# Double-buffering the Vector engine's half of the adjacency column sums and respacing the first- and third-layer epilogue steps across the streamed chunks

A Trainium2 kernel in raw Bass, reviewed for correctness before it was run.

## The reference

~~~python
import numpy as np
import jax
import jax.numpy as jnp
def _softmax(x, axis=-1):
    return jax.nn.softmax(x, axis=axis)
def _gelu(x):
    return jax.nn.gelu(x, approximate=True)
def _silu(x):
    return jax.nn.silu(x)
def _sigmoid(x):
    return jax.nn.sigmoid(x)
def _layernorm(x, axis=-1, eps=1e-5):
    m = jnp.mean(x, axis=axis, keepdims=True)
    v = jnp.var(x, axis=axis, keepdims=True)
    return (x - m) / jnp.sqrt(v + eps)
def _scatter_add(tgt, idx, src, axis=0):
    return tgt.at[idx].add(src)
def _segment_sum(src, seg, n):
    return jax.ops.segment_sum(src, seg, n)
kernel_name = 'mk_adj_resnorm_d4_adj_64_d46c98'
def setup_inputs(seed: int = 0):
    np.random.seed(seed)
    _w = jnp.asarray
    def _rec_inputs():
        import jax
        import jax.numpy as jnp
        _gk = jax.random.key(seed)
        x = -0.000929 + 1 * jax.random.normal(jax.random.fold_in(_gk, 1), (3327, 64), jnp.float32)
        _w = (1.0 + jnp.arange(3327, dtype=jnp.float32)) ** -0.5
        _w = _w / _w.mean()
        _pij = jnp.clip(0.00961827 * _w[:, None] * _w[None, :], 0.0, 1.0)
        _a = jax.random.uniform(jax.random.fold_in(_gk, 2), (3327, 3327)) < _pij
        _a = jnp.logical_or(_a, jnp.eye(3327, dtype=bool))
        _af = _a.astype(jnp.float32)
        _af = _af * jax.random.uniform(jax.random.fold_in(_gk, 3), (3327, 3327), jnp.float32, 0.05, 1)
        adj = _af
        return x, adj
    x, adj = _rec_inputs()
    def _L0_gnn_setup():
        import jax, jax.numpy as jnp
        import numpy as np
        N = 16384
        F_IN = 64
        F_OUT = 64
        key = jax.random.key(seed)
        k1, k2, k3 = jax.random.split(key, 3)
        features = jax.random.normal(k1, (N, F_IN), dtype=jnp.float32)
        adj = jax.random.uniform(k2, (N, N), dtype=jnp.float32)
        W = jax.random.normal(k3, (F_OUT, 2 * F_IN), dtype=jnp.float32)
        return {'features': features, 'adj': adj, 'W': W}
    _L0_gnn_all = _L0_gnn_setup()
    _L0_gnn_in = {k: v for k, v in _L0_gnn_all.items() if k in ('W', )}
    del _L0_gnn_all
    def _L1_gnn_setup():
        import jax, jax.numpy as jnp
        import numpy as np
        CURV = 1.0
        MIN_NORM = 1e-15
        TANH_CLIP = 1.0 - 1e-05
        def _mobius_add(x, y, c):
            x2 = jnp.sum(x * x, axis=-1, keepdims=True)
            y2 = jnp.sum(y * y, axis=-1, keepdims=True)
            xy = jnp.sum(x * y, axis=-1, keepdims=True)
            num = (1.0 + 2.0 * c * xy + c * y2) * x + (1.0 - c * x2) * y
            den = 1.0 + 2.0 * c * xy + c ** 2 * x2 * y2
            return num / jnp.maximum(den, MIN_NORM)
        def _logmap(x, y, c):
            sub = _mobius_add(-x, y, c)
            sub_norm = jnp.maximum(jnp.linalg.norm(sub, axis=-1, keepdims=True), MIN_NORM)
            x2 = jnp.sum(x * x, axis=-1, keepdims=True)
            lam_x = 2.0 / jnp.maximum(1.0 - c * x2, MIN_NORM)
            sqrt_c = jnp.sqrt(c)
            arg = jnp.clip(sqrt_c * sub_norm, 0.0, TANH_CLIP)
            return 2.0 / (sqrt_c * lam_x) * jnp.arctanh(arg) * sub / sub_norm
        def _expmap(x, v, c):
            v_norm = jnp.maximum(jnp.linalg.norm(v, axis=-1, keepdims=True), MIN_NORM)
            x2 = jnp.sum(x * x, axis=-1, keepdims=True)
            lam_x = 2.0 / jnp.maximum(1.0 - c * x2, MIN_NORM)
            sqrt_c = jnp.sqrt(c)
            second = jnp.tanh(sqrt_c * lam_x * v_norm / 2.0) * v / (sqrt_c * v_norm)
            return _mobius_add(x, second, c)
        key = jax.random.key(seed)
        k1, k2, k3 = jax.random.split(key, 3)
        N, C_IN, C_OUT = (1536, 64, 64)
        x = jax.random.normal(k1, (N, C_IN), dtype=jnp.float32) * 0.03
        adj = (jax.random.uniform(k2, (N, N)) < 0.02).astype(jnp.float32)
        bound = 1.0 / np.sqrt(C_IN)
        weight = jax.random.uniform(k3, (C_IN, C_OUT), dtype=jnp.float32, minval=-bound, maxval=bound)
        bias = jnp.zeros((C_OUT,), dtype=jnp.float32)
        return {'x': x, 'adj': adj, 'weight': weight, 'bias': bias}
    _L1_gnn_all = _L1_gnn_setup()
    _L1_gnn_in = {k: v for k, v in _L1_gnn_all.items() if k in ('weight', 'bias', )}
    del _L1_gnn_all
    def _L2_gnn_setup():
        import jax, jax.numpy as jnp
        import numpy as np
        N, D_IN, D_OUT = (16384, 64, 64)
        AVG_DEG = 32.0
        L2_EPS = 1e-12
        key = jax.random.key(seed)
        kx, ka, kw, kb = jax.random.split(key, 4)
        X = jax.random.normal(kx, (N, D_IN), dtype=jnp.float32)
        adj = (jax.random.uniform(ka, (N, N)) < AVG_DEG / N).astype(jnp.float32)
        bound = 1.0 / np.sqrt(2 * D_IN)
        W = jax.random.uniform(kw, (2 * D_IN, D_OUT), dtype=jnp.float32, minval=-bound, maxval=bound)
        b = jax.random.uniform(kb, (D_OUT,), dtype=jnp.float32, minval=-bound, maxval=bound)
        return {'X': X, 'adj': adj, 'W': W, 'b': b}
    _L2_gnn_all = _L2_gnn_setup()
    _L2_gnn_in = {k: v for k, v in _L2_gnn_all.items() if k in ('W', 'b', )}
    del _L2_gnn_all
    def _L3_gnn_setup():
        import jax, jax.numpy as jnp
        import numpy as np
        N, D_IN, D_OUT = (8192, 64, 64)
        MAX_NEIGH = 100
        DECAY = 0.5
        key = jax.random.key(seed)
        k1, k2, k3, k4 = jax.random.split(key, 4)
        stdv = 1.0 / np.sqrt(D_OUT)
        inputs = {'input': jax.random.normal(k1, (N, D_IN), dtype=jnp.float32), 'adj': jax.random.randint(k2, (N, N), 0, 2).astype(jnp.float32), 'weight': jax.random.uniform(k3, (D_IN, D_OUT), minval=-stdv, maxval=stdv, dtype=jnp.float32), 'bias': jax.random.uniform(k4, (D_OUT,), minval=-stdv, maxval=stdv, dtype=jnp.float32)}
        return inputs
    _L3_gnn_all = _L3_gnn_setup()
    _L3_gnn_in = {k: v for k, v in _L3_gnn_all.items() if k in ('weight', 'bias', )}
    del _L3_gnn_all
    return {
        "x": x,
        "adj": adj,
        "L0_gnn_W": _L0_gnn_in["W"],
        "L1_gnn_weight": _L1_gnn_in["weight"],
        "L1_gnn_bias": _L1_gnn_in["bias"],
        "L2_gnn_W": _L2_gnn_in["W"],
        "L2_gnn_b": _L2_gnn_in["b"],
        "L3_gnn_weight": _L3_gnn_in["weight"],
        "L3_gnn_bias": _L3_gnn_in["bias"],
    }
def reference(x, adj, L0_gnn_W, L1_gnn_weight, L1_gnn_bias, L2_gnn_W, L2_gnn_b, L3_gnn_weight, L3_gnn_bias):
    import jax
    import jax.numpy as jnp
    def _L0_gnn_ref(features, adj, W):
        import jax, jax.numpy as jnp
        import numpy as np
        N = 16384
        F_IN = 64
        F_OUT = 64
        neigh = jnp.matmul(adj, features)
        deg = jnp.sum(adj, axis=1, keepdims=True) + 1.0
        neigh = neigh / deg
        data = jnp.concatenate([features, neigh], axis=-1)
        return jnp.matmul(data, W.T)
    def _L1_gnn_ref(x, adj, weight, bias):
        import jax, jax.numpy as jnp
        import numpy as np
        CURV = 1.0
        MIN_NORM = 1e-15
        TANH_CLIP = 1.0 - 1e-05
        def _mobius_add(x, y, c):
            x2 = jnp.sum(x * x, axis=-1, keepdims=True)
            y2 = jnp.sum(y * y, axis=-1, keepdims=True)
            xy = jnp.sum(x * y, axis=-1, keepdims=True)
            num = (1.0 + 2.0 * c * xy + c * y2) * x + (1.0 - c * x2) * y
            den = 1.0 + 2.0 * c * xy + c ** 2 * x2 * y2
            return num / jnp.maximum(den, MIN_NORM)
        def _logmap(x, y, c):
            sub = _mobius_add(-x, y, c)
            sub_norm = jnp.maximum(jnp.linalg.norm(sub, axis=-1, keepdims=True), MIN_NORM)
            x2 = jnp.sum(x * x, axis=-1, keepdims=True)
            lam_x = 2.0 / jnp.maximum(1.0 - c * x2, MIN_NORM)
            sqrt_c = jnp.sqrt(c)
            arg = jnp.clip(sqrt_c * sub_norm, 0.0, TANH_CLIP)
            return 2.0 / (sqrt_c * lam_x) * jnp.arctanh(arg) * sub / sub_norm
        def _expmap(x, v, c):
            v_norm = jnp.maximum(jnp.linalg.norm(v, axis=-1, keepdims=True), MIN_NORM)
            x2 = jnp.sum(x * x, axis=-1, keepdims=True)
            lam_x = 2.0 / jnp.maximum(1.0 - c * x2, MIN_NORM)
            sqrt_c = jnp.sqrt(c)
            second = jnp.tanh(sqrt_c * lam_x * v_norm / 2.0) * v / (sqrt_c * v_norm)
            return _mobius_add(x, second, c)
        c = CURV
        deg = jnp.maximum(adj.sum(axis=1, keepdims=True), 1e-08)
        w = adj / deg
        log_ij = _logmap(x[:, None, :], x[None, :, :], c)
        agg = jnp.einsum('ij,ijc->ic', w, log_ij)
        transformed = agg @ weight + bias
        origin = jnp.zeros_like(transformed)
        return _expmap(origin, transformed, c)
    def _L2_gnn_ref(X, adj, W, b):
        import jax, jax.numpy as jnp
        import numpy as np
        N, D_IN, D_OUT = (16384, 64, 64)
        AVG_DEG = 32.0
        L2_EPS = 1e-12
        deg = jnp.clip(jnp.sum(adj, axis=1, keepdims=True) + 1.0, 1.0, None)
        h_neigh = (adj @ X + X) / deg
        concat = jnp.concatenate([X, h_neigh], axis=1)
        z = concat @ W + b
        out = jax.nn.relu(z)
        norm = jnp.linalg.norm(out, axis=1, keepdims=True)
        return out / jnp.maximum(norm, L2_EPS)
    def _L3_gnn_ref(input, adj, weight, bias):
        import jax, jax.numpy as jnp
        import numpy as np
        N, D_IN, D_OUT = (8192, 64, 64)
        MAX_NEIGH = 100
        DECAY = 0.5
        support = input @ weight
        mask = (adj != 0).astype(support.dtype)
        rank = jnp.cumsum(mask, axis=1)
        deg = rank[:, -1:]
        k = jnp.minimum(deg, float(MAX_NEIGH))
        pos = rank - (deg - k)
        w = mask * jnp.where(pos > 0, DECAY ** (k - pos), 0.0)
        out = w @ support + bias
        return out
    x = _layernorm(x + _L0_gnn_ref(x, adj, L0_gnn_W), axis=-1)
    x = _layernorm(x + _L1_gnn_ref(x, adj, L1_gnn_weight, L1_gnn_bias), axis=-1)
    x = _layernorm(x + _L2_gnn_ref(x, adj, L2_gnn_W, L2_gnn_b), axis=-1)
    x = _layernorm(x + _L3_gnn_ref(x, adj, L3_gnn_weight, L3_gnn_bias), axis=-1)
    return x
_drawn_inputs = setup_inputs
def setup_inputs(seed=0):
    import zlib
    import numpy as np
    out = dict(_drawn_inputs(seed))
    spreads = {'L1_gnn_bias': (0.0, 0.1)}
    factors = {'L2_gnn_b': 2.956}
    for name, (base, spread) in spreads.items():
        noise = np.random.default_rng([zlib.crc32(name.encode()), seed]).standard_normal(out[name].shape)
        drawn = base * np.exp(spread * noise) if base else spread * noise
        out[name] = jnp.asarray(drawn.astype(out[name].dtype))
    for name, factor in factors.items():
        out[name] = (out[name] * factor).astype(out[name].dtype)
    return out
~~~

## The kernel before

This version passed the check below.

Parts that the change does not touch are left out, as marked.

~~~python
import concourse.bass as bass
from concourse import mybir
from contextlib import ExitStack
import numpy as np
P = 128
N = 3327
NT = (N + P - 1) // P
NPAD = NT * P
C = 64
CA = C + 1
CW = 4
W = CW * P
CHUNKS = [(t, min(CW, NT - t)) for t in range(0, NT, CW)]
NC = len(CHUNKS)
NQ = NT // 2
SPLIT = 3
MAX_NEIGH = 100
LN_EPS = 1e-5
MIN_NORM = 1e-15
TANH_CLIP = 1.0 - 1e-05
LN_FLOOR = 1e-18
OFF_ID, OFF_TRI = 0, P
(OFF_W0X, OFF_W0N, OFF_W2X, OFF_W2N, OFF_B1, OFF_B2, OFF_B3, OFF_W1, OFF_W3,
 NPAR) = (2 * P + i * C for i in range(10))
KG = C + 2
DVE_Q = (3, 7, 11)
POOL_Q = tuple(q for q in range(NQ) if q not in DVE_Q)
RING = 8
MK = 5
MR = 2 * MK
WR = 4
def adj_resnorm_program(nc, adjT, xin, xTin, params, out):
    f32, bf16 = mybir.dt.float32, mybir.dt.bfloat16
    u8, i16 = mybir.dt.uint8, mybir.dt.int16
    ALU, ACT, AX = mybir.AluOpType, mybir.ActivationFunctionType, mybir.AxisListType.X
    PAIRS = [(A, J, min(nt, J - I0 + 1), min(nt, J - I0)) for A, (I0, nt) in enumerate(CHUNKS) for J in range(I0, NT)]
    NP_ = len(PAIRS)
    FIRST = [min(k for k, p in enumerate(PAIRS) if p[0] == A) for A in range(NC)]
    LAST = [max(k for k, p in enumerate(PAIRS) if p[0] == A) for A in range(NC)]
    MIRRORS = [sum(1 for p in PAIRS[:k + 1] if p[3]) for k in range(NP_)]
    FLUSH = [(A, max(t, I0 + 1), min(t + CW, NT)) for A, (I0, _) in enumerate(CHUNKS) for t in range(I0, NT, CW)]
    FLUSH_AT = [max(k for k, p in enumerate(PAIRS) if p[0] == A and p[1] < hi) for A, lo, hi in FLUSH]
    FLUSH_OF = {(p[0], p[1]): min(f for f in range(len(FLUSH)) if FLUSH_AT[f] >= k) for k, p in enumerate(PAIRS)}
    SIDE = [(FLUSH_AT[f] + 4, 0, f) for f in range(len(FLUSH))]
# ... lines 45 to 50 left out
    LOOP = NP_ + 3
    def side_work(s, steps):
        for turn, step, c in SIDE:
            if step in steps and (turn == s or (s == LOOP - 1 and turn > s)):
                steps[step](c)
    LOADS = [("c", c, q) for c in range(NC) for q in range(NQ)]
# ... lines 57 to 61 left out
    for n, (kind, k, _) in enumerate(LOADS):
        count[n % RING] += 32 if kind == "p" and PAIRS[k][3] else 16
        ARRIVE.append(count[n % RING])
    HUSE = [("m", 0), ("m", 1)]
    for s in range(LOOP):
        if 0 <= s - 2 < NP_ and PAIRS[s - 2][3]:
            HUSE.append(("h", s - 2))
        side_work(s, {9: lambda A: HUSE.extend([("m", 2 * A), ("m", 2 * A + 1)])})
    HB = {use: 6 + i % 2 for i, use in enumerate(HUSE)}
    ctx = ExitStack()
    with ctx:
        def sb(name, shape, dt=f32):
            return ctx.enter_context(nc.sbuf_tensor(name, shape, dt))
        def sem(name):
            return ctx.enter_context(nc.semaphore(name))
# ... lines 77 to 79 left out
        par = sb("par", [P, NPAR])
        XA = sb("XA", [P, NT, CA])
        XB = sb("XB", [P, NT, CA])
        w8 = sb("w8", [P, NT, NPAD], u8)
        ring = sb("ring", [P, RING, 2 * W])
        gramM = sb("gramM", [KG, NPAD])
        gramX = sb("gramX", [P, 2, 2, W])
        mirror = sb("mirror", [P, NPAD])
        scratch = sb("scratch", [P, 15, W])
        pb = sb("pb", [P, 2 * CW * C + 2 * CW * KG + CW * CA])
        tri = sb("tri", [P, P], bf16)
        neg = sb("neg", [P, P], bf16)
        s3 = (mirror[:, 0:NT * SPLIT * C // 2].bitcast(bf16)
              .rearrange("p (t s c) -> p t s c", s=SPLIT, c=C))
        small = sb("small", [P, 16, NT])
        cst = sb("cst", [P, 4])
        one = cst[:, 3:4]
        PS = ctx.enter_context(nc.psum_tensor("PS", [P, 8, W], f32))
        ident = par[:, OFF_ID:OFF_ID + P]
        b_all = lambda off, nt: par[:, off:off + C].unsqueeze(1).to_broadcast([P, nt, C])
        deg, dcl, rdeg0, rdeg2, x2, Bv, coef, Bc, n2, nrm, mean, var, std, rstd, sdot, Av = (
            small[:, i, :] for i in range(16))
        d2b = [scratch[:, i, :] for i in (0, 1)]
        rb = [scratch[:, i, :] for i in (2, 3, 4)]
        tb = d2b
        lpb = [scratch[:, i, :] for i in (5, 6)]
        lmb = [scratch[:, i, :] for i in (7, 8)]
        hb = [scratch[:, i, :] for i in (9, 10)]
        kdb = [scratch[:, i, :] for i in (11, 12)]
        ktb = [scratch[:, i, :] for i in (13, 14)]
        maskb = [scratch[:, i, :].bitcast(bf16).rearrange("p (j w) -> p j w", j=2) for i in (0, 1, 2, 11, 12)]
        runb = [scratch[:, (3, 4, 5, 6, 13)[i // 2], (i % 2) * W // 2:(i % 2 + 1) * W // 2].bitcast(bf16) for i in range(MR)]
        sum_pool = [gramX[:, i, :, :].rearrange("p a w -> p (a w)") for i in (0, 1)]
        sum_dve = scratch[:, 9:11, :].rearrange("p a w -> p (a w)")
        WB = NT * P // 2
        wide = [scratch[:, :, :].rearrange("p a w -> p (a w)")[:, i * WB:(i + 1) * WB].bitcast(i16)
                .rearrange("p (j w) -> p j w", j=NT) for i in range(WR)]
        widebf = [scratch[:, :, :].rearrange("p a w -> p (a w)")[:, i * WB:(i + 1) * WB].bitcast(bf16)
                  .rearrange("p (j w) -> p j w", j=NT) for i in range(WR)]
        accT = mirror[:, NPAD - W:NPAD]
        yb = pb[:, 0:CW * C].rearrange("p (t c) -> p t c", c=C)
        sq = pb[:, CW * C:2 * CW * C].rearrange("p (t c) -> p t c", c=C)
        rf = pb[:, 2 * CW * C:2 * CW * C + 2 * CW * KG].rearrange("p (t a c) -> p t a c", a=2, c=KG)
        pv = pb[:, 2 * CW * C + 2 * CW * KG:].rearrange("p (t c) -> p t c", c=CA)
        sqall = scratch[:, :, :].rearrange("p a w -> p (a w)")[:, 0:NT * C].rearrange("p (t c) -> p t c", c=C)
        s_par, s_x, s_xTin, s_out = sem("s_par"), sem("s_x"), sem("s_xTin"), sem("s_out")
        s_ld = [sem(f"s_ld{i}") for i in range(RING)]
        s_cst = sem("s_cst")
        s_dve, s_act = sem("s_dve"), sem("s_act")
        s_mask, s_run, s_odd, s_w8, s_cnt, s_sumd, s_sump, s_sum, s_xT2, s_xT2c = (
            sem("s_" + n) for n in ("mask", "run", "odd", "w8", "cnt", "sumd", "sump", "sum", "xT2", "xT2c"))
        S_ = {st: {n: sem(f"{n}{st}") for n in ("grp", "accT", "z", "var", "std", "feat", "new", "xT", "xTc",
                                                 "sup")} for st in (0, 2)}
        s_d2, s_D, s_relu, s_v, s_r, s_a, s_l, s_L, s_h, s_hT, s_kd, s_kt, s_agg = (
            sem("q_" + n) for n in ("d2", "D", "relu", "v", "r", "a", "l", "L", "h", "hT", "kd", "kt", "agg"))
        s_mT, s_mc, s_rf, s_t, s_lv, s_go1, s_fl = (sem("q_" + n) for n in ("mT", "mc", "rf", "t", "lv", "go1", "fl"))
        s_pacc, s_prow, s_pagg, s_pT, s_pTc, s_pz, s_pzr, s_n2, s_nrm, s_th, s_v1, s_sd1, s_x1 = (
            sem("p_" + n) for n in ("acc", "row", "agg", "T", "Tc", "z", "zr", "n2", "nrm", "th", "var", "std", "x1"))
        s_wdv, s_wac, s_l3, s_y3, s_v3, s_sd3, s_o3 = (sem("t_" + n) for n in ("wdv", "wac", "l3", "y", "var", "std", "o"))
        block = ctx.enter_context(nc.Block())
        def bc(ap, nt, c=C):
            return ap.unsqueeze(2).to_broadcast([P, nt, c])
        slot = lambda n: ring[:, n % RING, :]
        WACT = [I for I in range(NT) if I % 3 == 2]
        WDVE = [I for I in range(NT) if I % 3 != 2]
        G3 = CHUNKS
        def summed(g):
# ... lines 147 to 151 left out
        def _(sp):
            sp.dma_start(XA[:, :, 0:C], xin).then_inc(s_x, 16)
            sp.dma_start(par[:, :], params).then_inc(s_par, 16)
            for n, (kind, k, q) in enumerate(LOADS):
# ... lines 156 to 158 left out
                if m >= 0:
# ... lines 160 to 163 left out
                    elif m < L1_BASE:
                        wait(sp, s_mask, m + 1)
                        wait(sp, S_[0]["grp"], m + 1)
                        wait(sp, *summed(m))
                    else:
                        wait(sp, S_[2]["grp"], m - L2_BASE + 1)
                if kind == "c":
                    I0, nt = CHUNKS[k]
# ... lines 172 to 195 left out
        def _(pool):
# ... lines 197 to 199 left out
            nc.gpsimd.memset(cst[:, 2:3], -float(2 * P - MAX_NEIGH))
            nc.gpsimd.memset(one, 1.0).then_inc(s_cst, 1)
            for c in range(NC):
                w = CHUNKS[c][1] * P
                both = sum_pool[c % 2][:, 0:2 * w]
                load = lambda q: slot(c * NQ + q).rearrange("p (j w) -> p j w", j=2)[:, :, 0:w]
                sums = both.rearrange("p (j w) -> p j w", j=2)
                arrived(pool, c * NQ)
                wait(pool, s_sum, c - 1)
                for q in POOL_Q[1:]:
                    arrived(pool, c * NQ + q)
                    nc.gpsimd.tensor_tensor(sums, load(0) if q == 1 else sums, load(q), ALU.add).then_inc(s_sump, 1)
                    wait(pool, *summed(c * NQ + q))
            for s in range(NP_ + 3):
# ... lines 214 to 217 left out
                    nc.gpsimd.tensor_tensor(lpb[k % 2][:, 0:w], lpb[k % 2][:, 0:w], lmb[k % 2][:, 0:w],
                                       ALU.subtract).then_inc(s_L, 1)
                k = s - 2
                if 0 <= k < NP_:
                    w = PAIRS[k][2] * P
                    wait(pool, s_h, k + 1)
                    arrived(pool, L1_BASE + k)
                    wait(pool, s_agg, k - 1)
                    nc.gpsimd.tensor_tensor(kdb[k % 2][:, 0:w], hb[k % 2][:, 0:w], slot(L1_BASE + k)[:, 0:w],
                                       ALU.mult).then_inc(s_kd, 1)
        @block.vector
        def _(dve):
            chain = [0]
            def link(ins):
                chain[0] += 1
                ins.then_inc(s_dve, 1)
                dve.wait_ge(s_dve, chain[0])
            v = nc.vector
            def centre(y, lo, hi):
                link(v.reduce_sum(mean[:, lo:hi], y, AX))
                link(v.tensor_scalar(mean[:, lo:hi], mean[:, lo:hi], 1.0 / C, None, ALU.mult))
                return v.tensor_tensor(y, y, bc(mean[:, lo:hi], hi - lo), ALU.subtract)
            def norm_first(y, s, lo, hi, done):
                link(centre(y, lo, hi))
                link(v.tensor_tensor(s, y, y, ALU.mult))
                v.reduce_sum(var[:, lo:hi], s, AX).then_inc(done, 1)
            def norm_last(y, dst, lo, hi):
                link(v.reciprocal(rstd[:, lo:hi], std[:, lo:hi]))
                return v.tensor_tensor(dst, y, bc(rstd[:, lo:hi], hi - lo), ALU.mult)
            def column_sums(c):
                w = 2 * CHUNKS[c][1] * P
                wait(dve, s_sumd, (c + 1) * len(DVE_Q))
                wait(dve, s_sump, (c + 1) * (len(POOL_Q) - 1))
                v.tensor_tensor(sum_dve[:, 0:w], sum_dve[:, 0:w], sum_pool[c % 2][:, 0:w], ALU.add).then_inc(s_sum, 1)
            def post_b(st, c):
                I0, nt = CHUNKS[c]
                hi = I0 + nt
                q = S_[st]
                X = XA[:, I0:hi, 0:C]
                y, s = yb[:, 0:nt, :], sq[:, 0:nt, :]
                z = PS[:, 6, 0:nt * 2 * C].rearrange("p (t a c) -> p t a c", a=2, c=C)
                wait(dve, q["z"], c + 1)
                if st == 0:
                    link(v.tensor_copy(deg[:, I0:hi], PS[:, 5, 0:nt]))
                    link(v.tensor_scalar(rdeg0[:, I0:hi], deg[:, I0:hi], 1.0, None, ALU.add))
                    link(v.tensor_scalar(rdeg2[:, I0:hi], rdeg0[:, I0:hi], 1.0, None, ALU.max))
                    link(v.reciprocal(rdeg0[:, I0:hi], rdeg0[:, I0:hi]))
                    link(v.reciprocal(rdeg2[:, I0:hi], rdeg2[:, I0:hi]))
                    link(v.tensor_tensor(y, z[:, :, 0, :], bc(rdeg0[:, I0:hi], nt), ALU.mult))
                    link(v.tensor_tensor(y, z[:, :, 1, :], y, ALU.add))
                    link(v.tensor_tensor(y, y, X, ALU.add))
                else:
                    link(v.tensor_tensor(y, z[:, :, 0, :], bc(rdeg2[:, I0:hi], nt), ALU.mult))
                    link(v.tensor_tensor(y, z[:, :, 1, :], y, ALU.add))
                    link(v.tensor_tensor(y, y, b_all(OFF_B2, nt), ALU.add))
                    link(v.tensor_scalar(y, y, 0.0, None, ALU.max))
                    link(v.tensor_tensor(s, y, y, ALU.mult))
                    v.reduce_sum(n2[:, I0:hi], s, AX).then_inc(s_n2, 1)
                    wait(dve, s_nrm, 1 + c + 1)
                    link(v.tensor_scalar(nrm[:, I0:hi], nrm[:, I0:hi], 1e-12, None, ALU.max))
                    link(v.reciprocal(nrm[:, I0:hi], nrm[:, I0:hi]))
                    link(v.tensor_tensor(y, y, bc(nrm[:, I0:hi], nt), ALU.mult))
                    link(v.tensor_tensor(y, y, X, ALU.add))
                centre(y, I0, hi).then_inc(q["var"], 1)
            def post_c(st, c):
                I0, nt = CHUNKS[c]
                hi = I0 + nt
                q = S_[st]
                y, s = yb[:, 0:nt, :], sq[:, 0:nt, :]
                new = XB[:, I0:hi, 0:C]
                wait(dve, q["std"], c + 1)
                norm_last(y, new, I0, hi).then_inc(q["feat"], 1)
            def support(c):
                I0, nt = CHUNKS[c]
                wait(dve, S_[2]["sup"], c + 1)
                z = PS[:, 4, 0:nt * C].rearrange("p (t c) -> p t c", c=C)
                y, s = yb[:, 0:nt, :], sq[:, 0:nt, :]
                sc = float(2 ** (127 - MAX_NEIGH))
                link(v.tensor_scalar(y, z, sc, None, ALU.mult))
                link(v.tensor_copy(s3[:, I0:I0 + nt, 0, :], y))
                link(v.tensor_tensor(s, y, s3[:, I0:I0 + nt, 0, :], ALU.subtract))
                link(v.tensor_copy(s3[:, I0:I0 + nt, 1, :], s))
                v.tensor_tensor(s3[:, I0:I0 + nt, 2, :], s, s3[:, I0:I0 + nt, 1, :],
                                ALU.subtract).then_inc(s_x1, 1)
            v.memset(rf[:, :, 0, C + 1:KG], 1.0)
            v.memset(mirror[C:2 * C, 0:P], 0.0)
            wait(dve, s_par, 16)
            v.tensor_copy(tri[:, :], par[:, OFF_TRI:OFF_TRI + P]).then_inc(s_cst, 1)
            def hooks(st, c, q):
                if c < 0:
                    return
                if q == 0 and st == 0:
                    column_sums(c)
                if q == 6:
                    post_b(st, c)
                if q == 7:
                    post_c(st, c)
                if q == 10 and st == 2:
                    support(c)
            def mask(g):
                if g >= NC * NQ:
                    return
                c, q = divmod(g, NQ)
                w = CHUNKS[c][1] * P
                arrived(dve, g)
                wait(dve, s_cnt, 2 * (g - MK) + 2)
                v.tensor_scalar(maskb[g % MK][:, :, 0:w],
                                slot(g).rearrange("p (j w) -> p j w", j=2)[:, :, 0:w],
                                0.0, None, ALU.not_equal).then_inc(s_mask, 1)
            NG = NC * NQ
            mask(0)
            for g in range(NG):
                c, q = divmod(g, NQ)
                w = CHUNKS[c][1] * P
                wait(dve, s_mask, g + 1)
                t = 2 * g
                m = maskb[g % MK]
                wait(dve, s_cnt, t + 3 - MR)
                if q > 0:
                    wait(dve, s_run, g)
                    v.tensor_tensor(runb[(t + 1) % MR][:, 0:w], runb[t % MR][:, 0:w], m[:, 1, 0:w], ALU.add).then_inc(s_odd, 1)
                mask(g + 1)
                if q > 0:
                    wait(dve, s_odd, g - c)
                    last = v.tensor_tensor(runb[(t + 2) % MR][:, 0:w], runb[(t + 1) % MR][:, 0:w], m[:, 0, 0:w], ALU.add)
                else:
                    last = v.tensor_tensor(runb[(t + 2) % MR][:, 0:w], m[:, 1, 0:w], m[:, 0, 0:w], ALU.add)
                last.then_inc(s_run, 1)
                if q in DVE_Q:
                    sums = sum_dve[:, 0:2 * w].rearrange("p (j w) -> p j w", j=2)
                    load = slot(g).rearrange("p (j w) -> p j w", j=2)[:, :, 0:w]
                    if q == DVE_Q[0]:
                        wait(dve, S_[0]["z"], c)
                        v.tensor_copy(sums, load).then_inc(s_sumd, 1)
                    else:
                        wait(dve, s_sumd, summed(g)[1] - 1)
                        v.tensor_tensor(sums, sums, load, ALU.add).then_inc(s_sumd, 1)
                hooks(0, c - 1, q)
            for q in range(NQ):
                hooks(0, NC - 1, q)
            wait(dve, S_[0]["new"], NC)
            link(v.tensor_scalar(dcl[:, :], deg[:, :], 1e-8, None, ALU.max))
            link(v.reciprocal(dcl[:, :], dcl[:, :]))
            link(v.tensor_scalar(Bv[:, :], x2[:, :], -1.0, 1.0, ALU.mult, ALU.add))
            link(v.tensor_scalar(coef[:, :], Bv[:, :], MIN_NORM, 0.5, ALU.max, ALU.mult))
            link(v.tensor_tensor(coef[:, :], coef[:, :], dcl[:, :], ALU.mult))
            v.tensor_tensor(Bc[:, :], Bv[:, :], coef[:, :], ALU.mult).then_inc(s_go1, 1)
            def gram_rows(A):
                I0, nt = CHUNKS[A]
                x2c = x2[:, I0:I0 + nt].unsqueeze(2)
                wait(dve, S_[0]["xT"], NC)
                wait(dve, s_mT, 2 * A)
                for a in (0, 1):
                    v.tensor_copy(rf[:, 0:nt, a, 0:C], XB[:, I0:I0 + nt, 0:C])
                    v.tensor_copy(rf[:, 0:nt, a, C + a:C + a + 1], x2c)
                    last = v.memset(rf[:, 0:nt, a, C + 1 - a:C + 2 - a], 1.0)
                last.then_inc(s_rf, 1)
            def flush(f):
                A, lo, hi = FLUSH[f]
                if lo >= hi:
                    return
                wait(dve, s_agg, FLUSH_AT[f] + 1)
                wait(dve, s_fl, f)
                src = PS[C:2 * C, 2 + f % 2, (lo % CW) * P:(lo % CW + hi - lo) * P]
                dst = mirror[C:2 * C, lo * P:hi * P]
                if A == 0:
                    v.tensor_copy(dst, src).then_inc(s_fl, 1)
                else:
                    v.tensor_tensor(dst, src, dst, ALU.add).then_inc(s_fl, 1)
            def aggregate(A):
                lo, nt = CHUNKS[A]
                hi = lo + nt
                X = XB[:, lo:hi, 0:C]
                rows = PS[:, A % 2, 0:nt * P].rearrange("p (t a c) -> p t a c", a=2, c=C)
                V, U = pv[:, 0:nt, 0:C], pv[:, 0:nt, C:CA]
# ... lines 393 to 395 left out
                link(v.tensor_copy(pv[:, 0:nt, 1:CA], rows[:, :, 0, :]))
                link(v.tensor_tensor(pv[:, 0:nt, 1:CA], rows[:, :, 1, :], pv[:, 0:nt, 1:CA], ALU.add))
                link(v.tensor_reduce(pv[:, 0:nt, 0:1], pv[:, 0:nt, 1:C], AX, ALU.add, negate=True))
                link(v.tensor_tensor(p1, V, X, ALU.mult))
                link(v.reduce_sum(sdot[:, lo:hi], p1, AX))
                link(v.scalar_tensor_tensor(Av[:, lo:hi].unsqueeze(2), sdot[:, lo:hi].unsqueeze(2), -2.0, U, ALU.mult, ALU.add))
                link(v.tensor_tensor(Av[:, lo:hi], Av[:, lo:hi], coef[:, lo:hi], ALU.mult))
                link(v.tensor_tensor(p1, X, bc(Av[:, lo:hi], nt), ALU.mult))
                link(v.tensor_tensor(p2, V, bc(Bc[:, lo:hi], nt), ALU.mult))
                v.tensor_tensor(p2, p2, p1, ALU.subtract).then_inc(s_pagg, 1)
            def tangent(A):
# ... lines 407 to 409 left out
                wait(dve, s_pz, A + 1)
                link(v.tensor_tensor(XA[:, lo:hi, 0:C], z, b_all(OFF_B1, nt), ALU.add))
                link(v.tensor_tensor(yb[:, 0:nt, :], XA[:, lo:hi, 0:C], XA[:, lo:hi, 0:C], ALU.mult))
                link(v.reduce_sum(n2[:, lo:hi], yb[:, 0:nt, :], AX))
# ... lines 414 to 416 left out
            for s in range(LOOP):
# ... lines 418 to 438 left out
                k = s - 3
                if 0 <= k < NP_ and PAIRS[k][3]:
                    wm = PAIRS[k][3] * P
                    wait(dve, s_hT, MIRRORS[k])
# ... lines 443 to 447 left out
            Y = XA[:, :, 0:C]
# ... lines 449 to 454 left out
            link(v.tensor_tensor(Y, Y, bc(Av[:, :], NT), ALU.mult))
            link(v.tensor_tensor(Y, Y, XB[:, :, 0:C], ALU.add))
            norm_first(Y, sqall, 0, NT, s_v1)
            wait(dve, s_sd1, 1)
# ... lines 459 to 471 left out
            for g, (I0, nt) in enumerate(G3):
                hi = I0 + nt
                while todo and todo[0] < hi + WR:
                    widen(todo.pop(0))
                y, s = yb[:, 0:nt, :], sq[:, 0:nt, :]
                wait(dve, s_o3, g)
                wait(dve, s_l3, hi)
                for i in range(I0, hi, 2):
                    part = PS[:, (i // 2) % 4, 0:2 * SPLIT * C].rearrange("p (t s c) -> p t c s", s=SPLIT, c=C)
                    last = v.tensor_reduce(y[:, i - I0:i - I0 + 2, :], part, AX, ALU.add)
                last.then_inc(s_y3, 1)
                wait(dve, s_y3, g + 1)
                link(v.tensor_tensor(y, y, XB[:, I0:hi, 0:C], ALU.add))
                link(v.tensor_tensor(y, y, b_all(OFF_B3, nt), ALU.add))
                centre(y, I0, hi).then_inc(s_v3, 1)
                wait(dve, s_sd3, g + 1)
                norm_last(y, XA[:, I0:hi, 0:C], I0, hi).then_inc(s_o3, 1)
        @block.scalar
        def _(act):
            a = nc.scalar
            def copy_accT(st, c):
                nt = CHUNKS[c][1]
                wait(act, S_[st]["grp"], (c + 1) * NQ)
                wait(act, S_[st]["z"], c)
                a.copy(accT[:, 0:nt * P], PS[:, c % 2, 0:nt * P]).then_inc(S_[st]["accT"], 1)
            def deviation(lo, hi, ready, n, done):
                wait(act, ready, n)
# ... lines 499 to 502 left out
                ins.then_inc(s_act, 1)
                act.wait_ge(s_act, act_chain[0])
            def squares(y, dst, lo, hi):
                for i in range(hi - lo):
                    last = a.activation(sq[:, i, :], y[:, i, :], ACT.Square, accum_out=dst[:, lo + i:lo + i + 1])
                link(last)
            def norm_std(st, c):
                I0, nt = CHUNKS[c]
                if st == 2:
                    wait(act, s_n2, c + 1)
                    a.activation(nrm[:, I0:I0 + nt], n2[:, I0:I0 + nt], ACT.Sqrt).then_inc(s_nrm, 1)
                wait(act, S_[st]["var"], c + 1)
                squares(yb, var, I0, I0 + nt)
                deviation(I0, I0 + nt, S_[st]["var"], c + 1, S_[st]["std"])
            def features(c):
                I0, nt = CHUNKS[c]
                hi = I0 + nt
                wait(act, S_[0]["feat"], c + 1)
                squares(XB[:, I0:hi, 0:C], x2, I0, hi)
                wait(act, S_[0]["xT"], c)
                a.activation(XB[:, I0:hi, C:CA], x2[:, I0:hi].unsqueeze(2), ACT.Identity, bias=1.0)
                a.copy(rf[:, 0:nt, 0, C:C + 1], x2[:, I0:hi].unsqueeze(2))
                a.mul(rf[:, 0:nt, 0, 0:C], XB[:, I0:hi, 0:C], -2.0).then_inc(S_[0]["new"], 1)
            def copy_xT(st, c):
                I0, nt = CHUNKS[c]
                wait(act, S_[st]["xT"], c + 1)
                rows = KG if st == 0 else C
                a.copy(gramM[0:rows, I0 * P:(I0 + nt) * P], PS[0:rows, 7, 0:nt * P]).then_inc(S_[st]["xTc"], 1)
            def hooks(st, c, u):
                if c < 0:
                    return
                if u == 3:
                    copy_accT(st, c)
                if u == 14:
                    norm_std(st, c)
                if u == 17 and st == 0:
                    features(c)
                if u == 22:
                    copy_xT(st, c)
            wait(act, s_cst, 2)
            for t, c, u, J in tiles():
                I0, nt = CHUNKS[c]
                wait(act, s_cnt, t + 1)
                a.activation(w8[:, J, I0 * P:(I0 + nt) * P], PS[:, 2 + t % 3, 0:nt * P], ACT.Relu,
                             bias=cst[:, 2:3]).then_inc(s_w8, 1)
                hooks(0, c - 1, u)
            for u in range(NT):
                hooks(0, NC - 1, u)
            def moving_copy(A):
                nt = CHUNKS[A][1]
                for a_ in (0, 1):
                    use = 2 * A + a_
                    wait(act, s_mT, use + 1)
                    wait(act, s_D, FIRST[A - 1] if A >= 2 else 0)
                    a.copy(gramX[0:KG, A % 2, a_, 0:nt * P], PS[0:KG, HB[("m", use)], 0:nt * P]).then_inc(s_mc, 1)
            def acc_copy(A):
                lo, nt = CHUNKS[A]
                wait(act, s_agg, LAST[A] + 1)
                a.copy(mirror[0:C, lo * P:(lo + nt) * P], PS[0:C, A % 2, 0:nt * P]).then_inc(s_pacc, 1)
            def agg_copy(A):
                lo, nt = CHUNKS[A]
                wait(act, s_pT, A + 1)
                a.copy(mirror[0:C, lo * P:(lo + nt) * P], PS[0:C, A % 2, 0:nt * P]).then_inc(s_pTc, 1)
            steps = {1: acc_copy, 5: agg_copy, 10: moving_copy}
            a.preload_act_table_set("natural_log_exp_and_others")
            moving_copy(0)
            for s in range(LOOP):
                k = s
                if k < NP_:
# ... lines 572 to 605 left out
                a.copy(gramM[0:C, I0 * P:(I0 + nt) * P], PS[0:C, 7, 0:nt * P]).then_inc(s_xT2c, 1)
            for c in range(NC):
                for u in range(NT):
                    hooks(2, c, u)
            todo = [I for I in WACT if I >= WR]
            for g, (I0, nt) in enumerate(G3):
                while todo and todo[0] < I0 + nt + WR:
                    widen(todo.pop(0))
                wait(act, s_v3, g + 1)
                squares(yb, var, I0, I0 + nt)
                deviation(I0, I0 + nt, s_v3, g + 1, s_sd3)
        @block.tensor
        def _(pe):
            T = nc.tensor
            def project(st, c):
                I0, nt = CHUNKS[c]
                WX, WN = (OFF_W0X, OFF_W0N) if st == 0 else (OFF_W2X, OFF_W2N)
                wait(pe, s_xTin, 16)
                wait(pe, S_[st]["accT"], c + 1)
                wait(pe, S_[st]["var"], c)
                for i in range(nt):
                    o = i * 2 * C
                    cols = slice((I0 + i) * P, (I0 + i + 1) * P)
                    T.matmul(PS[:, 6, o:o + C], accT[:, i * P:(i + 1) * P], par[:, WN:WN + C],
                             start=True, stop=(st == 0))
                    if st == 2:
                        T.matmul(PS[:, 6, o:o + C], gramM[0:C, cols], par[0:C, WN:WN + C], start=False, stop=True)
                    last = T.matmul(PS[:, 6, o + C:o + 2 * C], gramM[0:C, cols], par[0:C, WX:WX + C],
                                    start=True, stop=True)
                if st == 0:
                    wait(pe, s_sum, c + 1)
                    w = nt * P
                    for i in range(nt):
                        T.matmul(PS[:, 5, i:i + 1], sum_dve[:, i * P:(i + 1) * P], one, start=True, stop=False)
                        last = T.matmul(PS[:, 5, i:i + 1], sum_dve[:, w + i * P:w + (i + 1) * P], one,
                                        start=False, stop=True)
                last.then_inc(S_[st]["z"], 1)
            def x_transposes(st, c):
                I0, nt = CHUNKS[c]
                wait(pe, S_[st]["new" if st == 0 else "feat"], c + 1)
                wait(pe, S_[st]["xTc"], c)
                for i in range(nt):
                    src = rf[:, i, 0, :] if st == 0 else XB[:, I0 + i, 0:C]
                    rows = KG if st == 0 else C
                    last = T.transpose(PS[0:rows, 7, i * P:(i + 1) * P], src, ident)
                last.then_inc(S_[st]["xT"], 1)
            def supports(c):
                I0, nt = CHUNKS[c]
                wait(pe, S_[2]["xTc"], c + 1)
                wait(pe, s_x1, 1 + c)
                for i in range(nt):
                    t = I0 + i
                    last = T.matmul(PS[:, 4, i * C:(i + 1) * C], gramM[0:C, t * P:(t + 1) * P],
                                    par[0:C, OFF_W3:OFF_W3 + C], start=True, stop=True)
                last.then_inc(S_[2]["sup"], 1)
            def hooks(st, c, q):
                if c < 0:
                    return
                if q == 2:
                    project(st, c)
                if q == 9:
                    x_transposes(st, c)
                if q == 11 and st == 2:
                    supports(c)
            def stream(st, base):
                sems = S_[st]
                for g in range(NC * NQ):
                    c, q = divmod(g, NQ)
                    w = CHUNKS[c][1] * P
                    J0 = NT - 2 - 2 * q
                    arrived(pe, base + g)
                    if q == 0:
                        wait(pe, sems["accT"], c - 1)
                    for half, jj in ((0, 1), (1, 0)):
                        last = T.matmul(PS[half * C:(half + 1) * C, c % 2, 0:w], XA[:, J0 + jj, 0:C],
                                        slot(base + g)[:, jj * W:jj * W + w], start=(q == 0), stop=(q == NQ - 1),
                                        skip_group_check=True)
                    last.then_inc(sems["grp"], 1)
                    for u in (2 * q, 2 * q + 1) if st == 0 else ():
                        t, jj = c * NT + u, 1 - u % 2
                        bank = PS[:, 2 + t % 3, 0:w]
                        wait(pe, s_mask, g + 1)
                        wait(pe, s_w8, t - 2)
                        last = T.matmul(bank, tri[:, :], maskb[g % MK][:, jj, 0:w], start=True, stop=(u == 0))
                        if u == 1:
                            last = T.matmul(bank, neg[:, :], maskb[g % MK][:, 1, 0:w], start=False, stop=True)
                        elif u > 1:
                            wait(pe, s_run, g if u % 2 == 0 else g + 1)
                            last = T.matmul(bank, neg[:, :], runb[t % MR][:, 0:w], start=False, stop=True)
                        last.then_inc(s_cnt, 1)
                    if st == 2 and g % 2 == 1 and g // 2 < NC:
                        own_transposes(g // 2)
                    hooks(st, c - 1, q)
                for q in range(NQ):
# ... lines 700 to 726 left out
            def gram(k):
                A, J, nb, _ = PAIRS[k]
                w = nb * P
                G = gramM[:, J * P:(J + 1) * P]
                wait(pe, s_mc, 2 * A + 2)
                wait(pe, s_relu, k)
                T.matmul(PS[:, 5, 0:w], G, gramX[0:KG, A % 2, 1, 0:w], start=True, stop=True).then_inc(s_d2, 1)
                wait(pe, s_v, k)
                T.matmul(PS[:, 4, 0:w], G, gramX[0:KG, A % 2, 0, 0:w], start=True, stop=True).then_inc(s_D, 1)
            def sum_rows(A):
                lo, nt = CHUNKS[A]
                wait(pe, s_pacc, A + 1)
                wait(pe, s_fl, max(f for f in range(len(FLUSH)) if FLUSH[f][0] <= A and FLUSH[f][1] < lo + nt) + 1)
                for i in range(nt):
                    last = T.transpose(PS[:, A % 2, i * P:(i + 1) * P], mirror[:, (lo + i) * P:(lo + i + 1) * P], ident)
# ... lines 742 to 747 left out
            def agg_project(A):
                lo, nt = CHUNKS[A]
                wait(pe, s_pTc, A + 1)
                for i in range(nt):
                    last = T.matmul(PS[:, A % 2, i * C:(i + 1) * C], mirror[0:C, (lo + i) * P:(lo + i + 1) * P],
                                    par[0:C, OFF_W1:OFF_W1 + C], start=True, stop=True)
                last.then_inc(s_pz, 1)
            steps = {2: sum_rows, 4: agg_transposes, 6: agg_project, 9: moving_transposes}
            wait(pe, S_[0]["xTc"], NC)
            wait(pe, s_w8, NC * NT)
            wait(pe, s_go1, 1)
            moving_transposes(0)
            gram(0)
            for s in range(LOOP):
# ... lines 762 to 772 left out
                if 0 <= k < NP_:
# ... lines 774 to 782 left out
                    for i in range(nb):
                        last = T.matmul(PS[0:C, A % 2, i * P:(i + 1) * P], XB[:, J, 1:CA], kdb[k % 2][:, i * P:(i + 1) * P],
                                        start=(k == FIRST[A] and i == 0), stop=(J == NT - 1), skip_group_check=True)
                        if i < nm:
                            last = T.matmul(PS[C:2 * C, 2 + f % 2, (J % CW) * P:(J % CW + 1) * P], XB[:, I0 + i, 1:CA],
                                            ktb[k % 2][:, i * P:(i + 1) * P], start=(J == FLUSH[f][1] and i == 0),
                                            stop=(i == nm - 1), skip_group_check=True)
                    last.then_inc(s_agg, 1)
                side_work(s, steps)
# ... lines 792 to 794 left out
            for I in range(NT):
# ... lines 796 to 802 left out
                for J in range(NT):
                    o = (I % 2) * SPLIT * C
                    last = T.matmul(PS[:, b, o:o + SPLIT * C], widebf[I % WR][:, J, :],
                                    s3[:, J, :, :].rearrange("p s c -> p (s c)"),
                                    start=(J == 0 and I % 2 == 0), stop=(J == NT - 1), skip_group_check=True)
                last.then_inc(s_l3, 1)
_INPUTS = ("adjT", "xin", "xT", "params")
def kernel(x, adj, L0_gnn_W, L1_gnn_weight, L1_gnn_bias, L2_gnn_W, L2_gnn_b, L3_gnn_weight, L3_gnn_bias):
# ... lines 811 to 824 left out
    arrays = {"adjT": adjT, "xin": xin, "xT": xT, "params": params}
    nc = bacc.Bacc("TRN2", target_bir_lowering=False, num_devices=1)
    args = [nc.dram_tensor(n, arrays[n].shape, mybir.dt.float32, kind="ExternalInput").ap() for n in _INPUTS]
    out = nc.dram_tensor("out", (P, NT, C), mybir.dt.float32, kind="ExternalOutput").ap()
# ... lines 829 to 833 left out
~~~

## The change

While the adjacency streams through for the first layer, the Vector engine and GpSimd each add up part of the tiles of a chunk, and a pair of small matmuls turns the combined sums into degrees. The change gives the Vector engine's partial sum two buffers, alternating by chunk. Starting a new chunk's sum then waits only for the projection of two chunks earlier. The merge of the two halves, the projection, the normalisation and the transposes of the preceding chunk move to later turns of the stream, so that no engine has to stop for another's result. The arithmetic is unchanged.

~~~diff
--- before.py
+++ after.py
@@ -109,9 +109,9 @@
         ktb = [scratch[:, i, :] for i in (13, 14)]
         maskb = [scratch[:, i, :].bitcast(bf16).rearrange("p (j w) -> p j w", j=2) for i in (0, 1, 2, 11, 12)]
         runb = [scratch[:, (3, 4, 5, 6, 13)[i // 2], (i % 2) * W // 2:(i % 2 + 1) * W // 2].bitcast(bf16) for i in range(MR)]
         sum_pool = [gramX[:, i, :, :].rearrange("p a w -> p (a w)") for i in (0, 1)]
-        sum_dve = scratch[:, 9:11, :].rearrange("p a w -> p (a w)")
+        sum_dve = [scratch[:, i:i + 2, :].rearrange("p a w -> p (a w)") for i in (7, 9)]
         WB = NT * P // 2
         wide = [scratch[:, :, :].rearrange("p a w -> p (a w)")[:, i * WB:(i + 1) * WB].bitcast(i16)
                 .rearrange("p (j w) -> p j w", j=NT) for i in range(WR)]
         widebf = [scratch[:, :, :].rearrange("p a w -> p (a w)")[:, i * WB:(i + 1) * WB].bitcast(bf16)
@@ -247,9 +247,9 @@
             def column_sums(c):
                 w = 2 * CHUNKS[c][1] * P
                 wait(dve, s_sumd, (c + 1) * len(DVE_Q))
                 wait(dve, s_sump, (c + 1) * (len(POOL_Q) - 1))
-                v.tensor_tensor(sum_dve[:, 0:w], sum_dve[:, 0:w], sum_pool[c % 2][:, 0:w], ALU.add).then_inc(s_sum, 1)
+                v.tensor_tensor(sum_dve[c % 2][:, 0:w], sum_dve[c % 2][:, 0:w], sum_pool[c % 2][:, 0:w], ALU.add).then_inc(s_sum, 1)
             def post_b(st, c):
                 I0, nt = CHUNKS[c]
                 hi = I0 + nt
                 q = S_[st]
@@ -305,13 +305,13 @@
             v.tensor_copy(tri[:, :], par[:, OFF_TRI:OFF_TRI + P]).then_inc(s_cst, 1)
             def hooks(st, c, q):
                 if c < 0:
                     return
-                if q == 0 and st == 0:
+                if q == 3 and st == 0:
                     column_sums(c)
                 if q == 6:
                     post_b(st, c)
-                if q == 7:
+                if q == 8:
                     post_c(st, c)
                 if q == 10 and st == 2:
                     support(c)
             def mask(g):
@@ -343,12 +343,12 @@
                 else:
                     last = v.tensor_tensor(runb[(t + 2) % MR][:, 0:w], m[:, 1, 0:w], m[:, 0, 0:w], ALU.add)
                 last.then_inc(s_run, 1)
                 if q in DVE_Q:
-                    sums = sum_dve[:, 0:2 * w].rearrange("p (j w) -> p j w", j=2)
+                    sums = sum_dve[c % 2][:, 0:2 * w].rearrange("p (j w) -> p j w", j=2)
                     load = slot(g).rearrange("p (j w) -> p j w", j=2)[:, :, 0:w]
                     if q == DVE_Q[0]:
-                        wait(dve, S_[0]["z"], c)
+                        wait(dve, S_[0]["z"], c - 1)
                         v.tensor_copy(sums, load).then_inc(s_sumd, 1)
                     else:
                         wait(dve, s_sumd, summed(g)[1] - 1)
                         v.tensor_tensor(sums, sums, load, ALU.add).then_inc(s_sumd, 1)
@@ -532,11 +532,11 @@
                 if c < 0:
                     return
                 if u == 3:
                     copy_accT(st, c)
-                if u == 14:
+                if u == 15:
                     norm_std(st, c)
-                if u == 17 and st == 0:
+                if u == 18 and st == 0:
                     features(c)
                 if u == 22:
                     copy_xT(st, c)
             wait(act, s_cst, 2)
@@ -635,10 +635,10 @@
                 if st == 0:
                     wait(pe, s_sum, c + 1)
                     w = nt * P
                     for i in range(nt):
-                        T.matmul(PS[:, 5, i:i + 1], sum_dve[:, i * P:(i + 1) * P], one, start=True, stop=False)
-                        last = T.matmul(PS[:, 5, i:i + 1], sum_dve[:, w + i * P:w + (i + 1) * P], one,
+                        T.matmul(PS[:, 5, i:i + 1], sum_dve[c % 2][:, i * P:(i + 1) * P], one, start=True, stop=False)
+                        last = T.matmul(PS[:, 5, i:i + 1], sum_dve[c % 2][:, w + i * P:w + (i + 1) * P], one,
                                         start=False, stop=True)
                 last.then_inc(S_[st]["z"], 1)
             def x_transposes(st, c):
                 I0, nt = CHUNKS[c]
@@ -660,11 +660,11 @@
                 last.then_inc(S_[2]["sup"], 1)
             def hooks(st, c, q):
                 if c < 0:
                     return
-                if q == 2:
+                if q == 4:
                     project(st, c)
-                if q == 9:
+                if q == 10:
                     x_transposes(st, c)
                 if q == 11 and st == 2:
                     supports(c)
             def stream(st, base):
~~~

## The check

The check is the build for the chip, then a run in the instruction-level simulator with its race detector on. The run must end, and the outputs must be finite and agree with the reference within bounds. The ways it can end:

A. it passes
B. a data race: two accesses to the same memory (SBUF, PSUM or DRAM) that nothing orders, a PSUM bank conflict among them
C. a semaphore race: a wait that different increments can meet, or an increment or clear that is not ordered with a wait and can change what the wait sees
D. deadlock or hang: instructions wait on each other for ever, whether the build finds the cycle, the simulator stops, or the run times out
E. NaN or inf turns up in an output or on the way
F. wrong values: finite, but they differ from the reference by more than the check allows
G. a read of memory that was never written or still holds another tile's data, or an access out of bounds
H. the build refuses the kernel: no space, an operand or instruction that the hardware rules do not allow, or a check of the builder such as low-precision accumulation
I. the chip stops the program with an error

## The review, before the run

Constants: `NT` = 26, `NC` = 7, `NQ` = 13. Chunk 6 has two tiles. `DVE_Q` gives 3 `s_sumd` increments per chunk, and `POOL_Q[1:]` gives 9 `s_sump` increments.

**Space.** The buffers are now scratch rows 7–8 and 9–10. During the first stream `maskb` holds rows 0, 1, 2, 11, 12 and `runb` holds 3, 4, 5, 6, 13, so there is no overlap. Rows 7–8 are `lmb` later. Its writers run behind `moving_copy(0)`, which waits on `s_mT`. The tensor engine issues those transposes after `s_go1` and after its last `project(0, 6)`. All reads and writes of the sums therefore precede the reuse.

**Reuse of a sum buffer.** The copy at (c,3) overwrites the buffer of chunk c-2. Its last reader is `project(0, c-2)`, which makes the (c-1)-th `z` increment. `wait(dve, S_[0]["z"], c - 1)` is exactly that count. For c = 0 and 1 nothing used the buffer before, and other calls already pass non-positive counts to `wait`.

**Merge.** At (c,3) the copy for chunk c now precedes `column_sums(c-1)`. That merge waits for `s_sumd >= 3c` when the value may already be 3c+1. Increment 3c is the final add of chunk c-1, only the Vector engine increments this semaphore, and its queue is FIFO, so the wait is sound. The copy writes the other parity. Every visible use is indexed: merge, accumulation and both matmuls. Chunk 6 writes and reads 512 columns.

**GpSimd buffers.** Chunk c overwrites `sum_pool[c % 2]` after `wait(pool, s_sum, c - 1)`, so merge c-2 is done. That merge sits at Vector turn (c-1,3) and of GpSimd's work needs only the finished chunk c-2. There is no cycle.

**Deadlock, the place of least trust.** The chain for chunk c-1 during chunk c is as follows.
- ACT u=3 copies `accT`. It needs `z >= c-1`, from PE turn (c-1,4).
- Vector (c,3) merges. It needs GpSimd's chunk c-1, plus the load for `mask(g + 1)`, that is (c,4). That load reuses the slot of (c-1,9), which every consumer can release.
- PE (c,4) projects after both. Its u=9 count tile already required ACT past u=6.
- Vector (c,6) runs `post_b`, which increments `var`.
- ACT u=15 runs `norm_std`. Its count tile needs `s_run` from Vector (c,7), which is issued before the turn-8 hook can block.
- Vector (c,8) runs `post_c` and waits only for that `std`.
- ACT u=18 runs `features`. The mask for (c,9) was issued inside turn 8 before `post_c`, so u=18's count can complete.
- PE (c,10) transposes after `new`. Its u=21 tile needs 19 relus, which end at u=18 before the hook, so ACT is not held behind PE.
- ACT u=22 copies. Its count tile comes from PE turn 11, after the transposes.

The Vector and ACT drain loops for chunk 6 keep the same order. The matching PE loop is only partly shown.

**Lost ordering.** The weaker `z` wait at turn 3 could have carried other hazards. `maskb` and `runb` reuse have their own `s_cnt` waits, slots are released through `s_mask`, `grp` and `summed`, and `post_b` waits for `z` itself. `yb` is rewritten by the next `post_b` only after a `z` that follows `x_transposes`, hence after `feat`.

**PSUM.** `project` rewrites banks 5 and 6 after `var >= c`, which follows the reads of both in `post_b(c-1)`. Bank 7 is guarded by `xTc`. In bank 5 each two-matmul column finishes before the next `start=True`. By the Trainium skill's PSUM page, clearing the bank's bits leaves the finished data alone.

**Third layer.** The moved hooks keep their relative order: project 4, transpose 10, support 11. `own_transposes` ends at g=13, before the first projection at g=17 and the bank 7 transposes at g=23.

**Numerics.** The operands and the order of additions are the same as before.

Chances: A 92%, B 3%, C 1%, D 2%, E 0.3%, F 0.7%, G 0.4%, H 0.5%, I 0.1%.

Forecast: A

## The result

The version passed the check.

## Why

The change holds because the buffer, the wait and the hook turns were moved together. The version before passed, this version passed, and no run with a part left out is shown. Every "would break" below is therefore reasoning from the code, not run.

**Reuse of the sum buffer.** At turn (c,3) the Vector engine starts chunk c's sum with `v.tensor_copy(sums, load)` into `sum_dve[c % 2]`. The previous user of that buffer is chunk c-2, and its last reader is the pair of matmuls in `project(0, c-2)`. That projection makes the (c-1)-th increment of `z`, and the copy waits for exactly that: `wait(dve, S_[0]["z"], c - 1)`. The same count is already waited for by `post_b(0, c-2)` at Vector turn (c-1,6), earlier in the same queue, so a smaller number in this one wait would not by itself expose the sums (not run).

**Copy and merge in one turn.** In the Vector loop the `DVE_Q` block stands before `hooks(0, c - 1, q)`. With the merge hook now at q = 3, the copy for chunk c is issued before `column_sums(c-1)`.
- Two buffers make this order safe: the copy and the merge touch opposite parities. With one buffer and the lower wait the copy would destroy chunk c-1's sum before the merge used it (not run).
- The old count would hang. For c = 1 the copy, ahead of the merge in the Vector queue, would wait for `z >= 1`. That increment comes from `project(0, 0)`, which waits for `s_sum >= 1`. The merge that increments `s_sum` stands behind the copy in the same queue (not run). Lowering the wait is thus a condition of the move, not only a speed-up.

**The merge's own wait.** `column_sums(c-1)` waits for `s_sumd >= 3c`, while the copy just issued raises the count to 3c+1. In the lines shown only the Vector engine increments this semaphore, and its queue is FIFO, so a value of 3c already implies the last add of chunk c-1.

**GpSimd's half.** `wait(pool, s_sum, c - 1)` releases `sum_pool[c % 2]` after merge c-2. That merge is issued at Vector turn (c-1,3) and of GpSimd's work it waits only for the finished chunk c-2, so the later merge closes no circle.

**Order of the epilogue steps.** For chunk c-1, during chunk c, they stand thus:
- Vector merge at turn 3, then PE projection at turn 4;
- `post_b` at Vector turn 6, then `norm_std` at ACT u = 15;
- `post_c` at Vector turn 8, then `features` at u = 18;
- PE transposes at turn 10, then `copy_xT` at u = 22.

Each blocking hook sits after the stream work that its supplier needs. The tile for u = 18 is issued in PE turn 9, before the transposes wait at turn 10. Its mask for turn 9 is issued by `mask(g + 1)` inside Vector turn 8, before `post_c` blocks. Had the transposes been set at PE turn 8, PE would wait for `new` ahead of the tile that ACT needs to reach `features` (not run).

**Space and PSUM.** Rows 7 to 10 of `scratch` are disjoint from the `maskb` and `runb` rows of the first stream. Their later use as `lmb` and `hb` lies behind `S_[0]["xTc"]` and `s_go1`. In the first stream `project` rewrites banks 5 and 6 only after `wait(pe, S_[st]["var"], c)`, which follows the reads in `post_b` of the chunk before.

**Not settled.** Some loader waits, the body of `summed` and the PE drain loop after the stream are left out above. That they fit the new turns rests on the pass, not on reading. Whether the respacing saves time is not shown.

## On a chip

The pass says nothing of speed: by the Trainium skill's SBUF page, a Vector instruction with two SBUF inputs contends with GpSimd instructions that read SBUF, and both engines still add during the stream. The code orders the changed accesses by semaphores and queue order and not by expected timing, so nothing shown points to a different result on a chip, but no chip run is shown.

## The review in hindsight

The forecast was right. Two steps decided it. The first was counting that the increment of `project(0, c-2)` is the (c-1)-th of `z`, in the review's words: "`wait(dve, S_[0]["z"], c - 1)` is exactly that count". The second was walking the epilogue turn by turn across Vector, ACT and PE, checking that each count tile is issued before the hook that could block its supplier.

Two things were left unsaid. `post_b(0, c-2)`, earlier in the Vector queue, already waits for `z >= c-1`, so the copy's own wait is not the sole guard of the buffer. And the review noted that "the copy for chunk c now precedes `column_sums(c-1)`" but treated the lower `z` count only as permitted. With the merge moved behind the copy, the old count would have made a cycle through `project` and `s_sum`, so the lower count was required.

The remark that every consumer of slot (c-1,9) "can release" was also stated more firmly than the visible lines allow, since part of the loader is left out; the pass agrees with it.

## What to carry to other kernels

When one buffer becomes two, find the last reader of the same copy and count which increment marks its end; check that the wait drops by no more than one generation, look for other waits in the same queue that already give that order, and see that every write and read takes the same index. When a step moves to a later turn, check the order of issue inside that turn too: a wait that was harmless behind the step can become a cycle in front of it. For each engine that both streams and runs epilogue hooks, check that the stream work a supplier needs is issued before the hook that waits for the supplier.
